# A change to a kernel

A Trainium2 kernel in Tile. Each change is traced through the code before it is run; then its result is given, and at the end why.

## The inputs

From the reference program:

~~~python
kernel_name = 'mk_seq_postln_d1_jaxref_r8_3449e5'
~~~

The reference program's inputs, by name, type and shape:

~~~text
L0_attn_x: float32 [2, 1024, 256]
L0_attn_Wq: float32 [256, 256]
L0_attn_Wk: float32 [256, 64]
L0_attn_Wv: float32 [256, 64]
L0_attn_Wo: float32 [256, 256]
L0_ffn_router_w: float32 [8, 256]
L0_ffn_gate_up_proj: float32 [8, 256, 1024]
L0_ffn_down_proj: float32 [8, 512, 256]
L0_ffn_shared_gate_w: float32 [256, 512]
L0_ffn_shared_up_w: float32 [256, 512]
L0_ffn_shared_down_w: float32 [512, 256]
~~~

## The kernel

This version passes the check below.

~~~python
from contextlib import ExitStack
import concourse.bass as bass
import concourse.tile as tile
from concourse import mybir
from concourse.bass import ts
from concourse.masks import make_identity
from concourse._compat import with_exitstack
F32 = mybir.dt.float32
I32 = mybir.dt.int32
AF = mybir.ActivationFunctionType
ALU = mybir.AluOpType
AX = mybir.AxisListType
PSUM = bass.MemoryType.PSUM
P = 128
N_HEAD = 16
N_KV = 4
REP = N_HEAD // N_KV
HD = 16
PAD = 32
ROW_POS = 0
ROW_MAX = 1
ROW_HEAD = 16
EPS = 1e-5
MASKED = -3.0e38
LEAD = 10
MANUAL = {
    mybir.EngineType.PE,
    mybir.EngineType.DVE,
    mybir.EngineType.Activation,
    mybir.EngineType.Pool,
}
def alibi_slopes():
    start = 2.0 ** (-(2.0 ** (-(4 - 3))))
    return [start * start**i for i in range(N_KV)]
@with_exitstack
def attn_moe_postln_kernel(
    ctx: ExitStack,
    tc: tile.TileContext,
    x: bass.AP,
    Wq: bass.AP,
    Wk: bass.AP,
    Wv: bass.AP,
    Wo: bass.AP,
    router_w: bass.AP,
    gate_up: bass.AP,
    down: bass.AP,
    sh_gate: bass.AP,
    sh_up: bass.AP,
    sh_down: bass.AP,
    out: bass.AP,
):
    nc = tc.nc
    B, T, C = x.shape
    E, _, F2 = gate_up.shape
    FF = F2 // 2
    KC = C // P
    FC = FF // P
    QT = T // P
    NTT = B * QT
    TB = 512
    TPB = TB // P
    HALF = N_KV // 2
    OWN = 2
    NO = NTT - OWN
    SOON = 4
    SLOTS = (E * OWN + NO) * P
    ROW = C + 4
    NUM, WT = C, C + 1
    GROUPS = [(0, QT), (QT + TPB, TPB), (QT, TPB)]
    scale = 1.0 / HD**0.5
    x_t = x.flatten_outer_dims().rearrange("(n p) c -> p n c", p=P)
    out_t = out.flatten_outer_dims().rearrange("(n p) c -> p n c", p=P)
    const = ctx.enter_context(tc.tile_pool(name="const", bufs=1))
    stat = ctx.enter_context(tc.tile_pool(name="stat", bufs=4))
    attn_scope = ExitStack()
    acon = attn_scope.enter_context(tc.tile_pool(name="acon", bufs=1))
    xs = const.tile([P, NTT, ROW], F32, tag="xs", name="xs")
    wq_raw = acon.tile([P, KC, C], F32, tag="wq_raw", name="wq_raw")
    wk_raw = acon.tile([P, KC, N_KV * HD], F32, tag="wk_raw", name="wk_raw")
    wv_sb = acon.tile([P, KC, N_KV * HD], F32, tag="wv", name="wv_sb")
    wo_sb = acon.tile([P, KC, C], F32, tag="wo", name="wo_sb")
    rw_raw = acon.tile([E, C], F32, tag="rw_raw", name="rw_raw")
    nc.sync.dma_start(out=xs[:, 0:4, :C], in_=x_t[:, 0:4, :])
    nc.scalar.dma_start(out=wq_raw, in_=Wq.rearrange("(c p) n -> p c n", p=P))
    nc.scalar.dma_start(out=wk_raw, in_=Wk.rearrange("(c p) n -> p c n", p=P))
    nc.scalar.dma_start(out=wv_sb, in_=Wv.rearrange("(c p) n -> p c n", p=P))
    for i in range(4, NTT, 4):
        nc.sync.dma_start(out=xs[:, i : i + 4, :C], in_=x_t[:, i : i + 4, :])
    nc.sync.dma_start(out=wo_sb, in_=Wo.rearrange("(c p) n -> p c n", p=P))
    nc.sync.dma_start(out=rw_raw, in_=router_w)
    sh_gu = const.tile([P, KC, F2], F32, tag="sh_gu", name="sh_gu")
    sh_d = const.tile([P, FC, C], F32, tag="sh_d", name="sh_d")
    nc.sync.dma_start(out=sh_gu[:, :, :FF], in_=sh_gate.rearrange("(c p) f -> p c f", p=P))
    nc.sync.dma_start(out=sh_gu[:, :, FF:], in_=sh_up.rearrange("(c p) f -> p c f", p=P))
    nc.sync.dma_start(out=sh_d, in_=sh_down.rearrange("(c p) n -> p c n", p=P))
    mnegs = []
    for i in range(2):
        m = acon.tile([P, REP, N_KV, PAD], F32, tag=f"mneg{i}", name=f"mneg{i}")
        nc.gpsimd.memset(m, 0.0)
        mnegs.append(m)
    ident = const.tile([P, P], F32, tag="ident", name="ident")
    make_identity(nc, ident)
    neg_half = const.tile([P, 1], F32, tag="neg_half", name="neg_half")
    nc.gpsimd.memset(neg_half, -0.5)
    wq_pad = acon.tile([P, KC, REP, N_KV, PAD], F32, tag="wq_pad", name="wq_pad")
    wk_pad = acon.tile([P, KC, N_KV, PAD], F32, tag="wk_pad", name="wk_pad")
    nc.vector.memset(wk_pad, 0.0)
    nc.vector.memset(wq_pad, 0.0)
    for c in range(KC):
        nc.vector.tensor_scalar_mul(
            wq_pad[:, c, :, :, ROW_HEAD : ROW_HEAD + HD],
            wq_raw[:, c, :].rearrange("p (g r d) -> p r g d", g=N_KV, d=HD),
            scale,
        )
        nc.vector.tensor_copy(
            wk_pad[:, c, :, ROW_HEAD : ROW_HEAD + HD],
            wk_raw[:, c, :].rearrange("p (g d) -> p g d", d=HD),
        )
    rowsel = acon.tile([P, 2], F32, tag="rowsel", name="rowsel")
    qbias = acon.tile([P, 1], F32, tag="qbias", name="qbias")
    slopes = acon.tile([P, N_KV], F32, tag="slopes", name="slopes")
    nc.vector.tensor_reduce(rowsel[:, 0:1], ident[:, ROW_POS::PAD], AX.X, ALU.add)
    nc.vector.tensor_reduce(rowsel[:, 1:2], ident[:, ROW_MAX::PAD], AX.X, ALU.add)
    for g, slope in enumerate(alibi_slopes()):
        nc.vector.tensor_scalar_mul(
            slopes[:, g : g + 1], ident[:, g * PAD + ROW_POS : g * PAD + ROW_POS + 1], slope
        )
    nc.vector.tensor_reduce(qbias, slopes, AX.X, ALU.add)
    kaug = acon.tile([P, T], F32, tag="kaug", name="kaug")
    nc.gpsimd.iota(
        kaug, [[1, T]], base=0, channel_multiplier=0, allow_small_or_imprecise_dtypes=True
    )
    nc.vector.tensor_scalar(kaug, kaug, rowsel[:, 0:1], rowsel[:, 1:2], ALU.mult, ALU.add)
    causal = acon.tile([P, P], F32, tag="causal", name="causal")
    nc.gpsimd.memset(causal, -MASKED)
    nc.gpsimd.affine_select(
        out=causal,
        in_=causal,
        pattern=[[-1, P]],
        compare_op=ALU.is_ge,
        fill=MASKED,
        base=0,
        channel_multiplier=1,
    )
    vs = []
    for b in range(B):
        v = acon.tile([P, QT, N_KV, PAD], F32, tag=f"v{b}", name=f"v_{b}")
        nc.gpsimd.memset(v, 0.0)
        nc.gpsimd.memset(v[:, :, :, HD : HD + 1], 1.0)
        vs.append(v)
    iota_e = const.tile([P, E], F32, tag="iota_e", name="iota_e")
    nc.gpsimd.iota(
        iota_e, [[1, E]], base=0, channel_multiplier=0, allow_small_or_imprecise_dtypes=True
    )
    ones = const.tile([P, P], F32, tag="ones", name="ones")
    nc.gpsimd.memset(ones, 1.0)
    before = const.tile([P, P], F32, tag="before", name="before")
    nc.gpsimd.affine_select(
        out=before,
        in_=ones,
        pattern=[[1, P]],
        compare_op=ALU.is_gt,
        fill=0.0,
        base=0,
        channel_multiplier=-1,
    )
    hot = const.tile([P, NTT, E], F32, tag="hot", name="hot")
    top = const.tile([P, NTT], F32, tag="top", name="top")
    first_e = const.tile([P, NTT], F32, tag="first_e", name="first_e")
    rank_f = const.tile([P, NTT], F32, tag="rank_f", name="rank_f")
    slots = const.tile([P, NTT], I32, tag="slots", name="slots")
    slots2 = const.tile([P, NTT], I32, tag="slots2", name="slots2")
    cum = const.tile([P, NTT + 1, E], F32, tag="cum", name="cum")
    nc.gpsimd.memset(cum[:, 0], 0.0)
    more_e = const.tile([P, NO], I32, tag="more_e", name="more_e")
    how_many = const.tile([P, 1], I32, tag="how_many", name="how_many")
    x1T = const.tile([P, KC, NTT * P], F32, tag="x1T", name="x1T")
    rwT = acon.tile([P, KC, E], F32, tag="rwT", name="rwT")
    logits = const.tile([P, NTT, E], F32, tag="logits", name="logits")
    slot_x = tc.dram_tile([SLOTS, ROW], F32, name="slot_x")
    z_dram = tc.dram_tile([NTT * P, C], F32, name="z_dram")
    slot_xt = slot_x.rearrange("(n p) c -> p n c", p=P)
    nc.gpsimd.iota(
        xs[:, :, NUM : NUM + 1].bitcast(I32), [[P, NTT], [0, 1]], base=0, channel_multiplier=1
    )
    nc.gpsimd.memset(xs[:, :, WT + 1 :], 0.0)
    def layernorm(t):
        st = stat.tile([P, nc.vector.BN_STATS_DIM], F32, tag="bn", name="bn")
        mv = stat.tile([P, nc.vector.BN_AGGR_DIM], F32, tag="mv", name="mv")
        rstd = stat.tile([P, 1], F32, tag="rstd", name="rstd")
        nc.vector.bn_stats(st, t)
        nc.vector.bn_aggr(mv, st)
        nc.vector.tensor_scalar_add(rstd, mv[:, 1:2], EPS)
        nc.gpsimd.tensor_tensor(rstd, rstd, neg_half, ALU.pow)
        return lambda: nc.vector.tensor_scalar(
            t, t, mv[:, 0:1], rstd, ALU.subtract, ALU.mult
        )
    def scatter(to, rows, index, last, group):
        inst = nc.gpsimd.indirect_dma_start(
            out=to,
            out_offset=bass.IndirectOffsetOnAxis(ap=index, axis=0),
            in_=rows,
            in_offset=None,
            bounds_check=last,
            oob_is_err=False,
        )
        tc.declare_no_dep(inst.ins, group=group, reason="rows differ")
        tc.add_to_no_dep_group(group, inst.ins)
    def scatter_x(tt, index):
        scatter(slot_x, xs[:, tt, :], index, SLOTS - 1, "x")
    with (
        tc.tile_pool(name="xT", bufs=1) as xTp,
        tc.tile_pool(name="qk", bufs=2) as qkp,
        tc.tile_pool(name="probT", bufs=4) as ptp,
        tc.tile_pool(name="rowmax", bufs=2) as mp,
        tc.tile_pool(name="y", bufs=2) as yp,
        tc.tile_pool(name="rt", bufs=1) as rtp,
        tc.tile_pool(name="sh", bufs=1) as shp,
        tc.tile_pool(name="ps_st", bufs=6, space=PSUM) as ps_st,
        tc.tile_pool(name="ps_y", bufs=1, space=PSUM) as ps_y,
        tc.tile_pool(name="ps_m", bufs=1, space=PSUM) as ps_m,
        tc.manual_schedule(engines=MANUAL),
    ):
        qT, kT, xT = {}, {}, {}
        empty = shp.tile([P, ROW], F32, tag="th", name="empty")
        nc.gpsimd.memset(empty, 0.0)
        nc.gpsimd.memset(empty[:, NUM : NUM + 1].bitcast(I32), NTT * P)
        nc.sync.dma_start(out=slot_xt, in_=empty.unsqueeze(1).broadcast_to([P, SLOTS // P, ROW]))
        def pj_tile(name):
            return ps_m.tile([P, 512], F32, tag="m", name=name)
        def own_tiles(b, xTb):
            xT[b] = xTb
            kT[b] = qkp.tile([P, T], F32, tag="kT", name=f"kT_{b}")
            qT[b] = qkp.tile([P, REP, T], F32, tag="qT", name=f"qT_{b}")
        def project(dst, b, w, cols):
            for c in range(KC):
                nc.tensor.matmul(
                    dst, lhsT=w(c), rhs=xT[b][:, c, cols], start=(c == 0), stop=(c == KC - 1)
                )
        def wq_of(r):
            return lambda c: wq_pad[:, c, r].rearrange("p g d -> p (g d)")
        def wk_of(c):
            return wk_pad[:, c].rearrange("p g d -> p (g d)")
        def bank(name):
            return ps_st.tile([P, 512], F32, tag="st", name=name)
        def turn_x(b, i):
            if b not in xT:
                xTb = ptp.tile([P, KC, T], F32, tag="pT", name=f"xT_{b}")
                own_tiles(b, xTb)
            for c in range(KC):
                tp = bank("xtp")
                for j in range(4):
                    nc.tensor.transpose(tp[:, ts(j, P)], xs[:, b * QT + i + j, ts(c, P)], ident)
                nc.scalar.copy(xT[b][:, c, i * P : (i + 4) * P], tp)
        def do_kv(b, i):
            cols = slice(i * P, (i + 4) * P)
            pj = bank("kpj")
            project(pj, b, wk_of, cols)
            nc.vector.tensor_add(kT[b][:, cols], pj, kaug[:, cols])
            pv = bank("vpj")[:, : 4 * N_KV * HD].rearrange("p (j g d) -> p j g d", j=4, d=HD)
            for j in range(4):
                for c in range(KC):
                    nc.tensor.matmul(
                        pv[:, j].rearrange("p g d -> p (g d)"),
                        lhsT=xT[b][:, c, ts(i + j, P)],
                        rhs=wv_sb[:, c, :],
                        start=(c == 0),
                        stop=(c == KC - 1),
                    )
            nc.scalar.copy(vs[b][:, i : i + 4, :, 0:HD], pv)
        def do_q(b, r, i):
            cols = slice(i * P, (i + 4) * P)
            for j in range(2):
                pj = bank("qpj")
                project(pj, b, wq_of(r + j), cols)
                nc.scalar.activation(qT[b][:, r + j, cols], pj, AF.Identity, bias=qbias)
        halves = [(b, i) for b in range(B) for i in range(0, QT, 4)][1:]
        def projections():
            pieces = []
            for h, after in zip(halves, [*halves[1:], None]):
                pieces.append((11, lambda h=h: do_kv(*h)))
                pieces.append((14, lambda h=h: do_q(h[0], 0, h[1])))
                if after:
                    pieces.append((4, lambda h=after: turn_x(*h)))
                pieces.append((14, lambda h=h: do_q(h[0], 2, h[1])))
            return pieces
        def first_projections():
            own_tiles(0, xTp.tile([P, KC, T], F32, tag="xT", name="xT_0"))
            cols = slice(0, 512)
            warm = bank("warm")
            zeros = mnegs[0].rearrange("p r g d -> p (r g d)")
            for i in range(2):
                nc.tensor.matmul(warm, lhsT=zeros[:, :P], rhs=zeros, start=True, stop=True)
            for c, copy in enumerate((nc.scalar.copy, nc.vector.tensor_copy)):
                tp = bank("xtp0")
                for j in range(4):
                    nc.tensor.transpose(tp[:, ts(j, P)], xs[:, j, ts(c, P)], ident)
                copy(xT[0][:, c, cols], tp)
            do_kv(0, 0)
            do_q(0, 0, 0)
            do_q(0, 2, 0)
            turn_x(*halves[0])
        def s_units(b, qt):
            units = [(0, REP, qt, 1)]
            done = 0
            while done < qt:
                n = 4 if qt - done >= 4 else 2 if qt - done >= 2 else 1
                units += [(r, 4 // n, done, n) for r in range(0, REP, 4 // n)]
                done += n
            return [(b, qt, *u) for u in units]
        rowmax, parts = {}, {}
        def start_s(unit, h, j):
            b, qt, r0, nr, key, n = unit
            if (b, qt) not in rowmax:
                rowmax[b, qt] = (
                    mp.tile([P, N_KV, REP, P], F32, tag="diag", name="diag"),
                    mp.tile([P, N_KV, REP, 4], F32, tag="past", name="past", bufs=6),
                )
                parts[b, qt] = {qt: 0}
            parts[b, qt].setdefault(key, len(parts[b, qt]))
            g = h * HALF + j
            rows = slice(g * PAD, (g + 1) * PAD)
            sp = bank("s_ps")
            return sp, [
                lambda r=r: nc.tensor.matmul(
                    sp[:, r * n * P : (r + 1) * n * P],
                    lhsT=qT[b][rows, r0 + r, ts(qt, P)],
                    rhs=kT[b][rows, key * P : (key + n) * P],
                    start=True,
                    stop=True,
                )
                for r in range(nr)
            ]
        def end_s(unit, h, sp, last):
            b, qt, r0, nr, key, n = unit
            diag, past = rowmax[b, qt]
            gs = slice(h * HALF, (h + 1) * HALF)
            if key != qt:
                for j in range(HALF):
                    nc.vector.tensor_reduce(
                        past[:, h * HALF + j, r0 : r0 + nr, parts[b, qt][key]],
                        sp[j].rearrange("p (r k) -> p r k", r=nr),
                        AX.X,
                        ALU.max,
                        negate=True,
                    )
                return
            if not last:
                for j in range(HALF):
                    nc.vector.tensor_tensor(
                        diag[:, h * HALF + j],
                        sp[j].rearrange("p (r k) -> p r k", r=REP),
                        causal.unsqueeze(1).broadcast_to([P, REP, P]),
                        ALU.min,
                    )
            else:
                for j in range(HALF):
                    nc.scalar.copy(
                        diag[:, h * HALF + j].rearrange("p r k -> p (r k)"), sp[j]
                    )
                nc.gpsimd.affine_select(
                    out=diag[:, gs],
                    in_=diag[:, gs],
                    pattern=[[0, REP * HALF], [-1, P]],
                    compare_op=ALU.is_ge,
                    fill=MASKED,
                    base=0,
                    channel_multiplier=1,
                )
            at(
                slot + (1 + last if slot < 0 else 2 + 2 * last),
                lambda: nc.vector.tensor_reduce(
                    past[:, gs, :, 0], diag[:, gs], AX.X, ALU.max, negate=True
                ),
            )
        qS = {}
        def join_maxima(b, qt):
            past = rowmax.pop((b, qt))[1]
            nc.vector.tensor_reduce(
                mnegs[qt % 2][:, :, :, ROW_MAX].rearrange("p r g -> p g r"),
                past[:, :, :, : len(parts[b, qt])],
                AX.X,
                ALU.min,
            )
        def spread_maxima(b, qt):
            mT = ps_m.tile([P, REP, P], F32, tag="m", name="mT")
            for r in range(REP):
                nc.tensor.transpose(
                    mT[:, r, :], mnegs[qt % 2][:, r].rearrange("p g d -> p (g d)"), ident
                )
            q = mp.tile([P, REP, P], F32, tag="qS", name="qS")
            nc.vector.tensor_add(q, qT[b][:, :, ts(qt, P)], mT)
            qS[b, qt] = q
        probs, yTs = {}, {}
        def start_t(b, qt, kt, h, j):
            g = h * HALF + j
            rows = slice(g * PAD, (g + 1) * PAD)
            tp = bank("t_ps")
            return tp, [
                lambda: nc.tensor.matmul(
                    tp,
                    lhsT=kT[b][rows, ts(kt, P)],
                    rhs=qS[b, qt][rows].rearrange("p r q -> p (r q)"),
                    start=True,
                    stop=True,
                )
            ]
        def end_t(b, qt, kt, h, tp):
            if (b, qt, kt) not in probs:
                if kt == qt:
                    p = ptp.tile([P, N_KV, 512], F32, tag="pD", name="pD", bufs=2)
                else:
                    p = ptp.tile([P, N_KV, 512], F32, tag="pT", name="pT")
                probs[b, qt, kt] = p
            p = probs[b, qt, kt][:, h * HALF : (h + 1) * HALF, :]
            if kt != qt:
                for j in range(HALF):
                    nc.scalar.activation(p[:, j], tp[j], AF.Exp)
                return
            for j in range(HALF):
                nc.scalar.copy(p[:, j], tp[j])
            nc.gpsimd.affine_select(
                out=p,
                in_=p,
                pattern=[[0, HALF * REP], [1, P]],
                compare_op=ALU.is_ge,
                fill=MASKED,
                base=0,
                channel_multiplier=-1,
            )
            at(
                slot + (3 + h if qt >= 3 else 1),
                lambda: nc.scalar.activation(p, p, AF.Exp),
            )
        def product(b, qt, kt, start, stop):
            p = probs.pop((b, qt, kt))
            if start:
                yTs[b, qt] = ps_y.tile([P, 512], F32, tag="y", name="yT")
            for g in range(N_KV):
                nc.tensor.matmul(
                    yTs[b, qt][g * PAD : (g + 1) * PAD],
                    lhsT=vs[b][:, kt, g, :],
                    rhs=p[:, g, :],
                    start=start,
                    stop=stop,
                )
            if stop:
                posts.append([slot + 1, finish(b, qt)])
                posts[-1].append(next(posts[-1][1]))
        def small_tile(shape, name):
            if bursts_left:
                return ps_m.tile(shape, F32, tag="m", name=name)
            return ps_st.tile(shape, F32, tag="st", name=name)
        def finish(b, qt):
            tt = b * QT + qt
            y_raw = yp.tile([P, REP, P], F32, tag="y_raw", name="y_raw")
            y_n = yp.tile([P, N_KV, REP, HD], F32, tag="y_n", name="y_n")
            y_nT = yp.tile([P, KC, P], F32, tag="y_nT", name="y_nT")
            nc.scalar.copy(y_raw.rearrange("p r q -> p (r q)"), yTs.pop((b, qt)))
            yield 2, 1
            yq = small_tile([P, REP, N_KV, PAD], "yq")
            for r in range(REP):
                nc.tensor.transpose(yq[:, r].rearrange("p g d -> p (g d)"), y_raw[:, r, :], ident)
            rs = stat.tile([P, REP, N_KV], F32, tag="rs", name="rs")
            nc.vector.reciprocal(rs, yq[:, :, :, HD])
            nc.vector.tensor_mul(
                y_n.rearrange("p g r d -> p r g d"),
                yq[:, :, :, 0:HD],
                rs.unsqueeze(3).broadcast_to([P, REP, N_KV, HD]),
            )
            yield 1, 1
            tp = small_tile([P, KC, P], "ytp")
            for c in range(KC):
                nc.tensor.transpose(
                    tp[:, c, :], y_n.rearrange("p g r d -> p (g r d)")[:, ts(c, P)], ident
                )
            nc.scalar.copy(y_nT, tp)
            yield 4, 1
            o_ps = small_tile([P, C], "o_ps")
            for c in range(KC):
                nc.tensor.matmul(
                    o_ps, lhsT=y_nT[:, c, :], rhs=wo_sb[:, c, :], start=(c == 0), stop=(c == KC - 1)
                )
            nc.vector.tensor_add(xs[:, tt, :C], xs[:, tt, :C], o_ps)
            norm = [layernorm(xs[:, tt, :C])]
            def end_norm():
                if norm:
                    norm.pop()()
            if s_queue:
                at(slot + 2, end_norm)
                yield 1, 4
            else:
                end_norm()
                yield 1, 1 + slot % 2
            end_norm()
            tp = small_tile([P, KC, P], "x1tp")
            for c in range(KC):
                nc.tensor.transpose(tp[:, c, :], xs[:, tt, ts(c, P)], ident)
            nc.scalar.copy(x1T[:, :, ts(tt, P)], tp)
            yield 2, 1
            lg = small_tile([P, E], "lg")
            for c in range(KC):
                nc.tensor.matmul(
                    lg,
                    lhsT=x1T[:, c, ts(tt, P)],
                    rhs=rwT[:, c, :],
                    start=(c == 0),
                    stop=(c == KC - 1),
                )
            nc.vector.tensor_copy(logits[:, tt, :], lg)
            seen.add(tt)
        def route(k, spread):
            t0, n = GROUPS[k]
            k0 = sum(g[1] for g in GROUPS[:k])
            full = [P, n, E]
            ts_ = slice(t0, t0 + n)
            hot_, top_, first_, rank_ = hot[:, ts_], top[:, ts_], first_e[:, ts_], rank_f[:, ts_]
            nc.vector.tensor_reduce(top_, logits[:, ts_], AX.X, ALU.max)
            nc.scalar.activation(xs[:, ts_, WT], top_, AF.Exp, scale=-1.0)
            nc.vector.tensor_tensor(
                hot_, logits[:, ts_], top_.unsqueeze(2).broadcast_to(full), ALU.is_equal
            )
            nc.vector.tensor_scalar_mul(hot_, hot_, -float(E))
            if spread:
                yield 0, 1
            nc.vector.tensor_add(hot_, hot_, iota_e.unsqueeze(1).broadcast_to(full))
            nc.vector.tensor_reduce(first_, hot_, AX.X, ALU.min)
            nc.vector.tensor_tensor(
                hot_, hot_, first_.unsqueeze(2).broadcast_to(full), ALU.is_equal
            )
            for t in range(n):
                if spread and t % 4 == 0:
                    yield 0, 1
                nc.vector.tensor_add(cum[:, k0 + t + 1], cum[:, k0 + t], hot[:, t0 + t])
            if spread:
                yield 0, 1
            nc.vector.tensor_scalar_add(xs[:, ts_, WT], xs[:, ts_, WT], 1.0)
            nc.vector.reciprocal(xs[:, ts_, WT], xs[:, ts_, WT])
            yield 2, 1
            rank = small_tile([P, QT, E], "rank")[:, :n]
            rank2 = rank.rearrange("p t e -> p (t e)")
            nc.tensor.matmul(
                rank2, lhsT=before, rhs=hot_.rearrange("p t e -> p (t e)"), start=True, stop=False
            )
            nc.tensor.matmul(
                rank2,
                lhsT=ones,
                rhs=cum[:, k0 : k0 + n].rearrange("p t e -> p (t e)"),
                start=False,
                stop=True,
            )
            place_f = rtp.tile([P, QT, E], F32, tag="place_f", name="place_f")[:, :n]
            slot_f = rtp.tile([P, QT], F32, tag="slot_f", name="slot_f")[:, :n]
            past_f = rtp.tile([P, QT], F32, tag="past_f", name="past_f")[:, :n]
            nc.vector.tensor_mul(place_f, rank, hot_)
            nc.vector.tensor_reduce(rank_, place_f, AX.X, ALU.add)
            if spread:
                yield 0, 1
            nc.vector.tensor_scalar(
                past_f, rank_, float(OWN * P), float(SLOTS), ALU.is_ge, ALU.mult
            )
            nc.vector.tensor_scalar(first_, first_, float(E), float(OWN * P), ALU.add, ALU.mult)
            nc.vector.tensor_add(slot_f, rank_, first_)
            nc.vector.tensor_add(slot_f, slot_f, past_f)
            nc.vector.tensor_copy(slots[:, ts_], slot_f)
            for tt in range(t0, t0 + n):
                if spread:
                    yield 0, 1
                scatter_x(tt, slots[:, tt : tt + 1])
        def shared_pieces(tb):
            h = []
            def gate_and_up(f):
                if not h:
                    h.append(mp.tile([P, FC, TB], F32, tag="diag", name="h_sh"))
                gu = [bank("gu_sh") for k in range(2)]
                for k in range(2):
                    for c in range(KC):
                        col = k * FF + f * P
                        nc.tensor.matmul(
                            gu[k],
                            lhsT=sh_gu[:, c, col : col + P],
                            rhs=x1T[:, c, ts(tb, TB)],
                            start=(c == 0),
                            stop=(c == KC - 1),
                        )
                th = shp.tile([P, TB], F32, tag="th", name="th")
                nc.scalar.activation(th, gu[0], AF.Tanh, scale=0.5)
                nc.vector.scalar_tensor_tensor(
                    h[0][:, f], th, 1.0, gu[0], ALU.add, ALU.mult
                )
                nc.vector.scalar_tensor_tensor(
                    h[0][:, f], h[0][:, f], 0.5, gu[1], ALU.mult, ALU.mult
                )
            def down(i):
                dp = bank("dp_sh").rearrange("p (j c) -> p j c", c=C)
                for j in range(2):
                    for f in range(FC):
                        nc.tensor.matmul(
                            dp[:, j],
                            lhsT=h[0][:, f, ts(i + j, P)],
                            rhs=sh_d[:, f, :],
                            start=(f == 0),
                            stop=(f == FC - 1),
                        )
                for j in range(2):
                    tt = tb * TPB + i + j
                    z = shp.tile([P, C], F32, tag="z", name="z_sh", bufs=2)
                    nc.vector.tensor_add(z, xs[:, tt, :C], dp[:, j])
                    nc.sync.dma_start(out=z_dram[ts(tt, P), :], in_=z)
            return [lambda f=f: gate_and_up(f) for f in range(FC)] + [
                lambda i=i: down(i) for i in range(0, TPB, 2)
            ]
        order = [(0, qt) for qt in range(QT)] + [(1, qt) for qt in reversed(range(QT))]
        steps, first = [], {}
        for b, qt in order:
            first[b, qt] = len(steps)
            steps += [(b, qt, kt) for kt in [qt, *range(qt)]]
        s_queue = [u for b, qt in order for u in s_units(b, qt)]
        slot = 0
        deferred, posts, products = [], [], []
        seen, routed = set(), 0
        bursts_left = True
        tail = [p for tb in (0, 1, 3) for p in shared_pieces(tb)]
        def at(when, what):
            deferred.append((when, what))
        def run(*bursts):
            bursts = [list(m) for m in bursts]
            while any(bursts):
                for m in bursts:
                    for mm in m[:1]:
                        mm()
                    del m[:1]
        def after_burst():
            for d in [d for d in deferred if d[0] <= slot]:
                deferred.remove(d)
                d[1]()
        def advance(p):
            p[2] = next(p[1], None)
            if p[2] is None:
                posts.remove(p)
            else:
                p[0] = slot + p[2][1]
        def pieces(room, gap_cost=2):
            while room > 0:
                for p in posts:
                    if p[0] <= slot and p[2][0] <= room:
                        room -= p[2][0] + gap_cost if p[2][0] else 0
                        advance(p)
                        break
                else:
                    return
        def maxima():
            n = 0
            for k in order:
                if slot == 2 * first[k] - 3:
                    join_maxima(*k)
                if slot == 2 * first[k] - 2:
                    spread_maxima(*k)
                    n += 1
            return n
        def start_route(spread):
            nonlocal routed
            if routed < len(GROUPS):
                t0, k = GROUPS[routed]
                if seen.issuperset(range(t0, t0 + k)):
                    posts.append([slot + 1, route(routed, spread)])
                    posts[-1].append(next(posts[-1][1]))
                    routed += 1
        def gap(room):
            nonlocal slot
            after_burst()
            start_route(True)
            if products and products[0][0] <= slot:
                product(*products.pop(0)[1])
                room -= 4
            room -= 4 * maxima()
            pieces(room)
            slot += 1
        def wide_gap():
            nonlocal slot
            after_burst()
            start_route(False)
            if products and products[0][0] <= slot + 1:
                product(*products.pop(0)[1])
            if not maxima():
                pieces(4, 4)
            slot += 1
            if tail:
                tail.pop(0)()
            after_burst()
            if not maxima():
                pieces(4, 4)
            slot += 1
        def last_gap():
            nonlocal slot
            slot += 1
            after_burst()
            start_route(False)
            while products:
                product(*products.pop(0)[1])
            pieces(12, 0)
            if tail:
                tail.pop(0)()
            slot += 1
        first_projections()
        rps = ps_m.tile([P, KC, E], F32, tag="m", name="rps")
        for c in range(KC):
            nc.tensor.transpose(rps[:, c, :], rw_raw[:, ts(c, P)], ident[:E, :E])
        nc.vector.tensor_copy(rwT, rps)
        fill = projections()
        total = left = sum(p[0] for p in fill)
        slot = -LEAD
        for k in range(LEAD):
            unit = s_queue.pop(0)
            sps = [[start_s(unit, h, j) for j in range(HALF)] for h in range(2)]
            run(*[m for hs in sps for _, m in hs])
            for h in range(2):
                end_s(unit, h, [sp for sp, _ in sps[h]], h == 1)
            while fill and left * LEAD > total * (LEAD - 1 - k):
                left -= fill[0][0]
                fill.pop(0)[1]()
            gap(0)
        for n, (b, qt, kt) in enumerate(steps):
            last = n + 1 == len(steps) or steps[n + 1][:2] != (b, qt)
            made = []
            if kt != qt:
                made.append((2 * n + 2, (b, qt, kt, kt == 0, False)))
            if last:
                ready = max(2 * n + 2, 2 * first[b, qt] + (7 if qt >= 3 else 4))
                made.append((ready, (b, qt, qt, qt == 0, True)))
            if s_queue:
                unit = s_queue.pop(0)
                for h in range(2):
                    t, s = [], []
                    for j in range(HALF):
                        t.append(start_t(b, qt, kt, h, j))
                        s.append(start_s(unit, 1 - h, j))
                    run(t[0][1], s[0][1], t[1][1], s[1][1])
                    end_t(b, qt, kt, h, [tp for tp, _ in t])
                    end_s(unit, 1 - h, [sp for sp, _ in s], h == 1)
                    if h == 1:
                        products += made
                    gap(6)
            else:
                t = [[start_t(b, qt, kt, h, j) for j in range(HALF)] for h in range(2)]
                run(*[m for hs in t for _, m in hs])
                for h in range(2):
                    end_t(b, qt, kt, h, [tp for tp, _ in t[h]])
                products += made
                wide_gap()
        bursts_left = False
        while products or posts or routed < len(GROUPS):
            last_gap()
        after_burst()
        for piece in tail:
            piece()
    attn_scope.close()
    with (
        tc.tile_pool(name="wgu", bufs=1) as wgup,
        tc.tile_pool(name="zt", bufs=1) as zp,
        tc.tile_pool(name="h", bufs=2) as hp,
        tc.tile_pool(name="act", bufs=2) as actp,
        tc.tile_pool(name="slot", bufs=4) as slp,
        tc.tile_pool(name="ps_gu", bufs=2, space=PSUM) as ps_gu,
        tc.tile_pool(name="ps_d", bufs=2, space=PSUM) as ps_d,
        tc.tile_pool(name="ps_t", bufs=2, space=PSUM) as ps_t,
        tc.tile_pool(name="rt2", bufs=1) as rtp,
        tc.manual_schedule(engines=MANUAL | {mybir.EngineType.SP}),
    ):
        wgu = wgup.tile([P, E, KC, F2], F32, tag="wgu", name="wgu")
        wd = wgup.tile([P, E, FC, C], F32, tag="wd", name="wd")
        def load(e):
            nc.sync.dma_start(out=wgu[:, e], in_=gate_up[e].rearrange("(c p) f -> p c f", p=P))
            nc.sync.dma_start(out=wd[:, e], in_=down[e].rearrange("(c p) n -> p c n", p=P))
        zts = []
        for i in range(4):
            z = zp.tile([P, OWN, C], F32, tag=f"zt{i}", name=f"zt{i}")
            nc.gpsimd.memset(z, 0.0)
            zts.append(z)
        def place_more():
            upto = rtp.tile([P, E, E], F32, tag="upto", name="upto")
            nc.gpsimd.memset(upto, 1.0)
            nc.gpsimd.affine_select(
                out=upto,
                in_=upto,
                pattern=[[1, E], [-1, E]],
                compare_op=ALU.is_ge,
                fill=0.0,
                base=0,
                channel_multiplier=0,
            )
            def iota(n, step, base, name):
                t = rtp.tile([P, n], F32, tag=name, name=name)
                nc.gpsimd.iota(
                    t,
                    [[step, n]],
                    base=base,
                    channel_multiplier=0,
                    allow_small_or_imprecise_dtypes=True,
                )
                return t
            starts = iota(NO, P, OWN * P, "starts")
            number = iota(NO, 1, 0, "number")
            own = iota(E, OWN, 0, "own")
            count = ps_t.tile([P, E], F32, tag="t", name="count")
            nc.tensor.matmul(count, lhsT=ones, rhs=cum[:, NTT], start=True, stop=True)
            n_e = rtp.tile([P, E], F32, tag="n_e", name="n_e")
            many = rtp.tile([P, E, NO], F32, tag="many", name="many")
            ends = rtp.tile([P, E], F32, tag="ends", name="ends")
            begin = rtp.tile([P, E], F32, tag="begin", name="begin")
            pairs = rtp.tile([P, E, E], F32, tag="pairs", name="pairs")
            further = rtp.tile([P, E], F32, tag="further", name="further")
            jump = rtp.tile([P, NTT], F32, tag="jump", name="jump")
            past_f = rtp.tile([P, NTT], F32, tag="past_f", name="past_f")
            place_f = rtp.tile([P, NTT, E], F32, tag="place_a", name="place_a")
            nc.vector.tensor_copy(n_e, count)
            shape = [P, E, NO]
            nc.vector.tensor_tensor(
                many,
                n_e.unsqueeze(2).broadcast_to(shape),
                starts.unsqueeze(1).broadcast_to(shape),
                ALU.is_gt,
            )
            nc.vector.tensor_reduce(begin, many, AX.X, ALU.add)
            nc.vector.tensor_mul(pairs, upto, begin.unsqueeze(1).broadcast_to([P, E, E]))
            nc.vector.tensor_reduce(ends, pairs, AX.X, ALU.add)
            nc.vector.tensor_sub(begin, ends, begin)
            nc.vector.tensor_sub(further, begin, own)
            nc.vector.tensor_scalar(
                further, further, float(P), float((E - 1) * OWN * P), ALU.mult, ALU.add
            )
            nc.vector.tensor_mul(
                place_f, hot, further.unsqueeze(1).broadcast_to([P, NTT, E])
            )
            nc.vector.tensor_reduce(jump, place_f, AX.X, ALU.add)
            nc.vector.tensor_add(jump, jump, rank_f)
            nc.vector.tensor_add(jump, jump, first_e)
            nc.vector.tensor_scalar(past_f, rank_f, float(OWN * P), None, ALU.is_lt)
            nc.vector.tensor_scalar_mul(past_f, past_f, float(SLOTS))
            nc.vector.tensor_add(jump, jump, past_f)
            nc.vector.tensor_copy(slots2, jump)
            past_e = rtp.tile([P, NO, E], F32, tag="many", name="past_e")
            tile_f = rtp.tile([P, NO], F32, tag="tile_f", name="tile_f")
            shape = [P, NO, E]
            nc.vector.tensor_tensor(
                past_e,
                ends.unsqueeze(1).broadcast_to(shape),
                number.unsqueeze(2).broadcast_to(shape),
                ALU.is_le,
            )
            nc.vector.tensor_reduce(tile_f, past_e, AX.X, ALU.add)
            nc.vector.tensor_scalar_min(tile_f, tile_f, float(E - 1))
            nc.vector.tensor_copy(more_e, tile_f)
            nc.vector.tensor_copy(how_many, ends[:, E - 1 : E])
        def shared(tb):
            xin = x1T[:, :, ts(tb, TB)]
            h = hp.tile([P, FC, TB], F32, tag="h", name="h")
            for f in range(FC):
                gp = ps_gu.tile([P, TB], F32, tag="g", name="gp")
                up = ps_gu.tile([P, TB], F32, tag="u", name="up")
                for dst, off in ((gp, 0), (up, FF)):
                    for c in range(KC):
                        nc.tensor.matmul(
                            dst,
                            lhsT=sh_gu[:, c, off + f * P : off + (f + 1) * P],
                            rhs=xin[:, c, :],
                            start=(c == 0),
                            stop=(c == KC - 1),
                        )
                sg = actp.tile([P, TB], F32, tag="sg", name="sg")
                nc.scalar.activation(sg, gp, AF.Silu)
                nc.vector.tensor_mul(h[:, f, :], sg, up)
            return h
        def shared_down(tb, h):
            for i in range(TPB):
                dp = ps_d.tile([P, C], F32, tag="d", name="dp")
                for f in range(FC):
                    nc.tensor.matmul(
                        dp,
                        lhsT=h[:, f, ts(i, P)],
                        rhs=sh_d[:, f, :],
                        start=(f == 0),
                        stop=(f == FC - 1),
                    )
                tt = tb * TPB + i
                z = actp.tile([P, C], F32, tag="z", name="z")
                nc.vector.tensor_add(z, xs[:, tt, :C], dp)
                nc.sync.dma_start(out=z_dram[ts(tt, P), :], in_=z)
        def fetch(first, n):
            row = slp.tile([P, n, ROW], F32, tag="row", name="row")
            nc.sync.dma_start(out=row, in_=slot_xt[:, first : first + n])
            return row
        def gather_z(k, row, n):
            z = zts[k % 4]
            for i in range(n):
                nc.gpsimd.indirect_dma_start(
                    out=z[:, i],
                    out_offset=None,
                    in_=z_dram,
                    in_offset=bass.IndirectOffsetOnAxis(
                        ap=row[:, i, NUM : NUM + 1].bitcast(I32), axis=0
                    ),
                    bounds_check=NTT * P - 1,
                    oob_is_err=False,
                )
            return z
        def weigh(row, n):
            for i in range(n):
                nc.vector.tensor_scalar_mul(
                    row[:, i, :C], row[:, i, :C], row[:, i, WT : WT + 1]
                )
        def turn(row, n):
            tp = ps_t.tile([P, KC, n, P], F32, tag="t", name="xtp")
            for i in range(n):
                for c in range(KC):
                    nc.tensor.transpose(tp[:, c, i, :], row[:, i, ts(c, P)], ident)
            xT = slp.tile([P, KC, n * P], F32, tag="xT", name="slot_xT", bufs=2)
            nc.scalar.copy(xT, tp.rearrange("p c n q -> p c (n q)"))
            return xT
        def norm_and_store(row, z, n, dps):
            last = []
            for i in range(n):
                dp = dps(i)
                nc.vector.tensor_add(z[:, i], z[:, i], dp)
                last.append(layernorm(z[:, i]))
            for i in range(n):
                last[i]()
                scatter(
                    out.flatten_outer_dims(),
                    z[:, i],
                    row[:, i, NUM : NUM + 1].bitcast(I32),
                    NTT * P - 1,
                    "out",
                )
        def gate_and_up(xT, e):
            h = hp.tile([P, FC, OWN * P], F32, tag="h", name="slot_h")
            for f in range(0, FC, 2):
                gp = ps_gu.tile([P, 2, OWN * P], F32, tag="g", name="gp")
                up = ps_gu.tile([P, 2, OWN * P], F32, tag="u", name="up")
                for dst, off in ((gp, 0), (up, FF)):
                    for j in range(2):
                        for c in range(KC):
                            col = off + (f + j) * P
                            nc.tensor.matmul(
                                dst[:, j],
                                lhsT=wgu[:, e, c, col : col + P],
                                rhs=xT[:, c, :],
                                start=(c == 0),
                                stop=(c == KC - 1),
                            )
                sg = actp.tile([P, 2, OWN * P], F32, tag="sg", name="sg")
                nc.scalar.activation(sg, gp, AF.Silu)
                nc.vector.tensor_mul(h[:, f : f + 2], sg, up)
            return h
        def down_and_norm(row, z, h, e):
            def dps(i):
                dp = ps_d.tile([P, C], F32, tag="d", name="dp")
                for f in range(FC):
                    nc.tensor.matmul(
                        dp,
                        lhsT=h[:, f, ts(i, P)],
                        rhs=wd[:, e, f, :],
                        start=(f == 0),
                        stop=(f == FC - 1),
                    )
                return dp
            norm_and_store(row, z, OWN, dps)
        def gate_and_up_more(xT, e):
            gp = ps_gu.tile([P, FF], F32, tag="g", name="gp")
            up = ps_gu.tile([P, FF], F32, tag="u", name="up")
            for dst, off in ((gp, 0), (up, FF)):
                for c in range(KC):
                    nc.tensor.matmul(
                        dst,
                        lhsT=xT[:, c, :],
                        rhs=wgu[:, bass.ds(e, 1), c, off : off + FF],
                        start=(c == 0),
                        stop=(c == KC - 1),
                    )
            sg = actp.tile([P, FF], F32, tag="sg", name="sg")
            nc.scalar.activation(sg, gp, AF.Silu)
            h = slp.tile([P, FF], F32, tag="more_h", name="more_h", bufs=2)
            nc.vector.tensor_mul(h, sg, up)
            return h
        def turn_h(h):
            tp = ps_t.tile([P, FC, P], F32, tag="t", name="htp")
            for f in range(FC):
                nc.tensor.transpose(tp[:, f, :], h[:, ts(f, P)], ident)
            hT = slp.tile([P, FC, P], F32, tag="hT", name="slot_hT", bufs=2)
            nc.scalar.copy(hT, tp)
            return hT
        def down_and_norm_more(row, z, hT, e):
            def dps(i):
                dp = ps_d.tile([P, C], F32, tag="d", name="dp")
                for f in range(FC):
                    nc.tensor.matmul(
                        dp,
                        lhsT=hT[:, f, :],
                        rhs=wd[:, bass.ds(e, 1), f, :],
                        start=(f == 0),
                        stop=(f == FC - 1),
                    )
                return dp
            norm_and_store(row, z, 1, dps)
        def expert_of(j):
            return nc.values_load(
                more_e[0:1, j : j + 1],
                engines=(mybir.EngineType.PE,),
                min_val=0,
                max_val=E - 1,
                skip_runtime_bounds_check_because="a count of at most E, bounded by E - 1",
            )
        for e in range(2):
            load(e)
        h = shared(2)
        rows = {e: fetch(e * OWN, OWN) for e in range(2)}
        shared_down(2, h)
        weigh(rows[0], OWN)
        zs = {0: gather_z(0, rows[0], OWN)}
        xTs, hTs = {0: turn(rows[0], OWN)}, {}
        again = list(range(NTT))
        for e in range(E):
            if e + 2 < E:
                load(e + 2)
                rows[e + 2] = fetch((e + 2) * OWN, OWN)
            else:
                j = e + 2 - E
                rows[E + j] = fetch(E * OWN + j, 1)
            n = OWN if e + 1 < E else 1
            weigh(rows[e + 1], n)
            hTs[e] = gate_and_up(xTs.pop(e), e)
            xTs[e + 1] = turn(rows[e + 1], n)
            if e > 0:
                down_and_norm(rows.pop(e - 1), zs.pop(e - 1), hTs.pop(e - 1), e - 1)
            zs[e + 1] = gather_z(e + 1, rows[e + 1], n)
            if e == 0:
                place_more()
            k = 4 if e == 0 else 3 if e < 3 else 2
            for tt in again[:k]:
                scatter_x(tt, slots2[:, tt : tt + 1])
            del again[:k]
        def go_on(js, rows, zs, xTs, hTs):
            es = {}
            for j in js:
                k = E + j
                es[j] = expert_of(j)
                if j + 2 in js:
                    rows[k + 2] = fetch(E * OWN + j + 2, 1)
                if j + 1 in js:
                    weigh(rows[k + 1], 1)
                h = gate_and_up_more(xTs.pop(k), es[j])
                if j + 1 in js:
                    xTs[k + 1] = turn(rows[k + 1], 1)
                if j > js[0]:
                    down_and_norm_more(rows[k - 1], zs[k - 1], hTs.pop(k - 1), es[j - 1])
                elif hTs:
                    down_and_norm(rows[k - 1], zs[k - 1], hTs.pop(k - 1), k - 1)
                if j + 1 in js:
                    zs[k + 1] = gather_z(k + 1, rows[k + 1], 1)
                hTs[k] = turn_h(h)
            k = E + js[-1]
            down_and_norm_more(rows[k], zs[k], hTs.pop(k), es[js[-1]])
        go_on(range(SOON), rows, zs, xTs, hTs)
        n = nc.values_load(
            how_many[0:1, 0:1],
            min_val=0,
            max_val=NO,
            skip_runtime_bounds_check_because="a sum of tiles, at most NO by their definition",
        )
        with tc.If(n > SOON):
            for j in range(SOON, NO):
                row = fetch(E * OWN + j, 1)
                weigh(row, 1)
                z = gather_z(E + j, row, 1)
                k = E + j
                go_on([j], {k: row}, {k: z}, {k: turn(row, 1)}, {})
_INS = [
    "L0_attn_x",
    "L0_attn_Wq",
    "L0_attn_Wk",
    "L0_attn_Wv",
    "L0_attn_Wo",
    "L0_ffn_router_w",
    "L0_ffn_gate_up_proj",
    "L0_ffn_down_proj",
    "L0_ffn_shared_gate_w",
    "L0_ffn_shared_up_w",
    "L0_ffn_shared_down_w",
]
_OUTS = [((2, 1024, 256), "float32")]
def kernel(**inputs):
    import numpy as _np
    import concourse.bacc as _bacc
    import concourse.tile as _tile
    from concourse import mybir as _mybir
    from concourse.bass_utils import run_bass_kernel_spmd as _run
    nc = _bacc.Bacc("TRN2", target_bir_lowering=False, num_devices=1)
    arrays, args = {}, []
    for name in _INS:
        a = _np.ascontiguousarray(inputs[name])
        arrays[f"in_{name}_dram"] = a
        args.append(
            nc.dram_tensor(
                f"in_{name}_dram", a.shape, _mybir.dt.from_np(a.dtype), kind="ExternalInput"
            ).ap()
        )
    for i, (shape, dtype) in enumerate(_OUTS):
        dt = _mybir.dt.from_np(_np.dtype(dtype))
        args.append(nc.dram_tensor(f"out_{i}_dram", shape, dt, kind="ExternalOutput").ap())
    with _tile.TileContext(nc) as tc:
        attn_moe_postln_kernel(tc, *args)
    r = _run(nc, [arrays], core_ids=[0])
    got = tuple(r.results[0][f"out_{i}_dram"] for i in range(len(_OUTS)))
    return got[0]
~~~

## The check

Each version is built for the chip and then run in the instruction-level simulator with its race detector on. The run must end, and the outputs must be finite and agree with the reference within bounds. A version can fail by a data race, a semaphore race, a deadlock, NaN or inf, wrong values, a read of memory that it has not written, or a refusal by the build. The simulator fills memory that was never written with NaN and refuses most reads of bytes that still belong to an earlier tile. Tile gives a tile its slot at its first write; tiles of one tag take their slots in the order in which the code first writes them, while other ready work may be reordered; a deadlock over slots is found when the kernel is built.

## Change 1, to the kernel above

~~~diff
--- before.py
+++ after.py
@@ -301,11 +301,10 @@
             do_q(0, 2, 0)
             turn_x(*halves[0])
         def s_units(b, qt):
-            units = [(0, REP, qt, 1)]
-            done = 0
-            while done < qt:
-                n = 4 if qt - done >= 4 else 2 if qt - done >= 2 else 1
-                units += [(r, 4 // n, done, n) for r in range(0, REP, 4 // n)]
+            units, done = [], 0
+            while done <= qt:
+                n = 4 if qt + 1 - done >= 4 else 2 if qt + 1 - done >= 2 else 1
+                units = [(r, 4 // n, done, n) for r in range(0, REP, 4 // n)] + units
                 done += n
             return [(b, qt, *u) for u in units]
         rowmax, parts = {}, {}
@@ -317,7 +316,8 @@
                     mp.tile([P, N_KV, REP, 4], F32, tag="past", name="past", bufs=6),
                 )
                 parts[b, qt] = {qt: 0}
-            parts[b, qt].setdefault(key, len(parts[b, qt]))
+            if key != qt:
+                parts[b, qt].setdefault(key, len(parts[b, qt]))
             g = h * HALF + j
             rows = slice(g * PAD, (g + 1) * PAD)
             sp = bank("s_ps")
@@ -335,29 +335,31 @@
             b, qt, r0, nr, key, n = unit
             diag, past = rowmax[b, qt]
             gs = slice(h * HALF, (h + 1) * HALF)
-            if key != qt:
+            has_diag = key + n == qt + 1
+            past_n = n - has_diag
+            heads = slice(r0, r0 + nr)
+            sp = [t.rearrange("p (r k) -> p r k", r=nr) for t in sp]
+            if past_n:
                 for j in range(HALF):
                     nc.vector.tensor_reduce(
-                        past[:, h * HALF + j, r0 : r0 + nr, parts[b, qt][key]],
-                        sp[j].rearrange("p (r k) -> p r k", r=nr),
+                        past[:, h * HALF + j, heads, parts[b, qt][key]],
+                        sp[j][:, :, : past_n * P],
                         AX.X,
                         ALU.max,
                         negate=True,
                     )
+            if not has_diag:
                 return
-            if not last:
-                for j in range(HALF):
-                    nc.vector.tensor_tensor(
-                        diag[:, h * HALF + j],
-                        sp[j].rearrange("p (r k) -> p r k", r=REP),
-                        causal.unsqueeze(1).broadcast_to([P, REP, P]),
-                        ALU.min,
-                    )
-            else:
-                for j in range(HALF):
-                    nc.scalar.copy(
-                        diag[:, h * HALF + j].rearrange("p r k -> p (r k)"), sp[j]
-                    )
+            for j in range(HALF):
+                to, block = diag[:, h * HALF + j, heads], sp[j][:, :, past_n * P :]
+                if last:
+                    nc.scalar.copy(to, block)
+                else:
+                    bound = causal.unsqueeze(1).broadcast_to([P, nr, P])
+                    nc.vector.tensor_tensor(to, block, bound, ALU.min)
+            if r0 + nr < REP:
+                return
+            if last:
                 nc.gpsimd.affine_select(
                     out=diag[:, gs],
                     in_=diag[:, gs],
@@ -652,9 +654,9 @@
         def maxima():
             n = 0
             for k in order:
+                if slot == 2 * first[k] - 4:
+                    join_maxima(*k)
                 if slot == 2 * first[k] - 3:
-                    join_maxima(*k)
-                if slot == 2 * first[k] - 2:
                     spread_maxima(*k)
                     n += 1
             return n
@@ -670,11 +672,12 @@
             nonlocal slot
             after_burst()
             start_route(True)
-            if products and products[0][0] <= slot:
+            full = bool(products) and products[0][0] <= slot
+            if full:
                 product(*products.pop(0)[1])
-                room -= 4
-            room -= 4 * maxima()
-            pieces(room)
+            if maxima() or (full and len(posts) < 2):
+                room = 1
+            pieces(room, 4)
             slot += 1
         def wide_gap():
             nonlocal slot
~~~

### Trace

1. The diff, hunk by hunk.
 - `s_units`: diagonal block merged into the last key chunk, and chunks prepended.
 - `start_s`: `parts` column assigned only when `key != qt`. Touches the `past` columns.
 - `end_s`: one unit may hold past keys and diagonal keys. Touches `sp` (PSUM tag "st"), `diag` (pool `mp`, tag "diag", 2 slots), `past` (6 slots) and the slot at which the deferred reduce is queued.
 - `maxima`: join at `2 * first[k] - 4`, spread at `2 * first[k] - 3`. Touches `mnegs`, `mT` (tag "m", 1 slot) and `qS` (2 slots).
 - `gap`: room becomes 1 after a spread, or after a product with few posts. `pieces(room, 4)`.

2. Unit counts. Old: one diagonal unit plus `n` units per chunk of `n` keys, so qt+1. New: chunks cover qt+1 keys, so again qt+1.
 - qt=0: (0,4,0,1). qt=1: (0,2,0,2),(2,2,0,2).
 - qt=2: (0,4,2,1) and then two units of key 0. qt=3: four units with nr=1, n=4.
 - qt=7: four units of key 4, then four of key 0.
 The total stays 72, matching the 72 steps. Every `sp` is nr·n·128 = 512 columns, one bank. Closed.

3. Does the join read an unwritten `past` column? `parts[b, qt] = {qt: 0}` reserves column 0 for the diagonal.
 - qt=6: keys 6, 4, 0 give columns 0, 1, 2. The chunk with key 6 has `past_n = 0` and does no past reduce.
 - qt=7: key 4 (past_n=3) gives column 1, key 0 gives column 2.
 - qt=0: key equals qt, only column 0.
 Every column counted by `len(parts[b, qt])` gets a writer, and at most 3 of 4 are used. Closed.

4. Operand shapes for qt=1. `sp[j][:, :, :128]` is [P,2,128] and reduces into `past[:, g, heads, 1]`, [P,2]. `to` and `block` are [P,2,128], and `bound` is broadcast to [P,2,128]. Each DVE instruction has one PSUM input, `causal` being in SBUF; ACT may read PSUM. GpSimd only touches `diag` in SBUF. Legal.

5. Can one half be masked by DVE for some heads and by GpSimd for others? That needs `last` to change for a half in the middle of a diagonal chunk. In the lead, half 1 is last; in the main loop `end_s(unit, 1 - h, ..., h == 1)` makes half 0 last. The lead takes 10 units = 1+2+3+4, exactly qt 0 to 3. No chunk straddles. The early return `if r0 + nr < REP` leaves the select and the reduce until all four heads are written. Closed.

6. Join times. Unit u is handled at step u-10, so the last unit for qt=7 ends at slot 2f-20+15 = 2f-5, before the join at 2f-4. Its diagonal chunk ends with the fourth unit, at slot 2f-13, and the reduce is queued for 2f-9, also before the join. For (0,0): unit at -10, reduces at -9 and -8, join -4. For (0,1): units at -9 and -8, last reduce -6, join -2. For (0,3): last unit at -1, reduces at 0 and 1, join 8. Closed.

7. `qS` and `mT`. A spread at 2·first-3 needs the `qS` of two tiles back to have finished its bursts. For (1,0): spread 139, while (1,2) uses steps 66..68, slots up to 137. Earlier tiles leave more. Each "m" tile has its readers in the same generator segment as its writer, so an earlier spread cannot cut between them. Closed.

8. Lifetime of `diag`, two slots. The deferred reduce is now queued by the last diagonal unit rather than the first unit. Early: (0,2) writes at -7 into the slot of (0,0), last read at -8. (0,3) writes at -4, with (0,1) read by -6. (0,5) writes at 10, with (0,3) read by 1. Late: `first` is 62 for (1,3), 66 for (1,2), 69 for (1,1), 71 for (1,0). (1,3) has its last unit at step 55, slot 111, reduce at 115; (1,1) writes at slot 118. (1,2) reduces by 117; (1,0) writes at 122. Between the score tiles all is well.

9. The tag has another user: `mp.tile([P, FC, TB], F32, tag="diag", name="h_sh")` in `gate_and_up`. Is a slot free when it is first written?
 - (1,1) new: units 69 and 70 run at steps 59 and 60. The second runs `end_s` for the last half at slot 121, so `at(slot + (… 2 + 2 * last))` queues its reduce for 125.
 - (1,0): unit 71 at step 61, slots 122 and 123; reduces queued for 124 and 127.
 - After step 61 `s_queue` is empty and slot is 124, so step 62 takes `wide_gap`.
 - `wide_gap` at 124: `after_burst()` issues entries up to 124, only the first half of (1,0). Then `slot += 1` gives 125, then `tail.pop(0)()` runs before the second `after_burst()`.
 - That piece is `gate_and_up(0)`. Its DVE `scalar_tensor_tensor` into `h[0][:, f]` is the first write of `h_sh`.
 At that point in the code the reduce of (1,1) (125) and that of (1,0) (127) are both still to be issued, so both "diag" slots are held.

10. Does another line release a slot first? The reduce of (1,1) is issued by the `after_burst()` that follows the tail piece, on the vector engine, behind the `h_sh` write. `MANUAL` includes `EngineType.DVE` and the block is under `tc.manual_schedule(engines=MANUAL)`, so DVE keeps the code's order. The `h_sh` write waits for the slot of (1,1), whose last reader stands behind that write on the same engine. DVE keeps the code's order, so nothing overtakes. This is a cycle. Before the change, the diagonal of (1,1) was unit 69 alone, slot 119, reduce at 123, issued in the gap of slot 123, so one slot was free at 125. That accounts for the passing version.

11. Is the tail piece really there at step 62? `tail` holds pieces for tb 0, 1, 3 and is popped only in `wide_gap` and `last_gap`, so its first element is `gate_and_up(0)`, with `h` empty. Its `x1T` columns come from b=0 tiles 0..3, finished much earlier.

12. Remaining places. `past`: about four tiles live against 6 slots. `gap`: room 1 slows the posts, but slots without a ready product keep room 6; `finish` issues its `y_raw` copy at once, so `ps_y` is released. The early posts (product of (0,0) at slot 4, first piece at 5) keep up. No earlier failure is evident there.

13. Weighing. Arithmetic, masks and join order hold. The slot cycle over tag "diag" at slot 125 depends on no data and follows from code order on DVE, so it precedes any run. The forecast is a deadlock over slots, found when the kernel is built; the remaining doubt is how strictly manual scheduling pins the DVE order.

Verdict before the run: it deadlocks (chance of passing: 5 in 100).

### Result

The version deadlocked.

~~~text
DeadlockException: Deadlock detected!
Tile h_sh_3330 (needed by I-3339, InstTensorScalarPtr from kernel.py::590) is waiting for a slot of tag 'diag' of pool 'rowmax' (bufs=2); all of that tag's slots are held by diag_3151, diag_3252.
Tile th_3369 (needed by I-3370, InstActivation from kernel.py::589) is waiting for a slot of tag 'th' (without tag= or offset=, a tile's tag is its name) of pool 'sh' (bufs=1); all of that tag's slots are held by th_3337.
Tile t_ps_3385 (needed by I-3389, InstMatmult from kernel.py::402) is waiting for a slot of tag 'st' of pool 'ps_st' (bufs=6); all of that tag's slots are held by gu_sh_3331, gu_sh_3332, gu_sh_3363, gu_sh_3364, t_ps_3383, t_ps_3384.
If the tiles on a line above must be live at the same time, raise bufs= for their tag or give some of them another tag.
  line 1113, in kernel: with _tile.TileContext(nc) as tc:
~~~

## Trying a fix

Steps 9 and 10 found it: h_sh_3330, first written by I-3339, waits for a "diag" slot held by diag_3151 and diag_3252, likely (1,1) and (1,0). The (1,1) reduce, due at 125, must precede the tail piece; the th_3369 and t_ps_3385 lines follow from this.

~~~diff
--- before.py
+++ after.py
@@ -689,7 +689,7 @@
                 pieces(4, 4)
             slot += 1
+            after_burst()
             if tail:
                 tail.pop(0)()
-            after_burst()
             if not maxima():
                 pieces(4, 4)
~~~

At slot 125 the last reduce of (1,1) now stands before the h_sh write on DVE, and its inputs come from earlier code, so one slot is released. The (1,0) reduce, due at 127, precedes the next tail piece too. Tail pieces defer nothing, so the moved call misses nothing. The new order also moves deferred exponentials and norms ahead of the piece; they need only earlier work. The remaining risk is a fault in the later, so far unbuilt part. Chance of passing: 87 in 100.

The patched version passed the check.

The run confirms that the moved `after_burst()` clears the deadlock and that nothing later fails the check; the patched version was not run on a chip. The patch cures the fault for the check. It keeps change 1 whole, and gives up only issuing the tail piece ahead of the deferred work due in that half of `wide_gap`. `last_gap` already calls `after_burst()` before its tail piece. The try is wrong that deferred norms move too: `at(slot + 2, end_norm)` is reached only while `s_queue` holds units, and its last call, at slot 119, is due at 121, before the first `wide_gap`. Besides the reduces, only deferred exponentials move.

## Why change 1 failed

`MANUAL` includes DVE, so code order stands there, and a first write cannot wait for a slot whose last reader comes later on the same engine. That rule follows from the code and the message. Before the change, the diagonal of (1,1) was unit 69 alone; its last reduce was issued in the gap of slot 123, before `wide_gap` began, so a slot was free.

On a chip. The build stops while the instructions are being ordered, so no program exists and nothing reaches a chip.

The trace in hindsight. Steps 9 and 10 decided it, and they hold.

Step 7 is false in "Earlier tiles leave more": (0,2) spreads at slot 3 after (0,0) ends at slot 1, a margin of 2, equal to 139 − 137 for (1,0).

Step 12 is false in "slots without a ready product keep room 6": `if maxima() or` sets room to 1 after a spread even with no product, and the lead calls `gap(0)`.

The result settles the doubt about how strictly `MANUAL` fixes the DVE order. The patched version's pass shows that the masks, the join times and the new `gap` room together meet the check; no run tested one of those hunks alone.

To carry over. When a change makes the last read of a tile come later in the code, list every other user of that pool tag. At each first write, check that one of the tag's slots is free, or can become free through work that does not stand behind that write on a manually ordered engine and needs neither that write nor work that does. The other slots may still be held.
